# A change to a kernel

A Trainium2 kernel in raw Bass. Each change is traced through the code before it is run; then its result is given, and at the end why.

## The inputs

From the reference program:

~~~python
kernel_name = 'mk_gnn_ffn_d1_gnn_r64_75e456'
~~~

The reference program's inputs, by name, type and shape:

~~~text
x: float32 [10000, 1024]
src: int32 [5000]
dst: int32 [5000]
L0_gnn_rms_w: float32 [1024]
L0_gnn_W_down: float32 [1024, 256]
L0_gnn_Wl: float32 [256, 256]
L0_gnn_Wr: float32 [256, 256]
L0_gnn_att: float32 [4, 64]
L0_gnn_W_up: float32 [256, 1024]
L0_ffn_expert_tokens: float32 [8, 1024]
L0_ffn_W1: float32 [8, 1024, 64]
L0_ffn_b1: float32 [8, 64]
L0_ffn_W2: float32 [8, 64, 64]
L0_ffn_b2: float32 [8, 64]
L0_ffn_W3: float32 [8, 64, 1024]
L0_ffn_b3: float32 [8, 1024]
~~~

## The kernel

This version passes the check below. Parts that the changes do not touch are left out, as marked.

~~~python
from contextlib import ExitStack
import concourse.bass as bass
from concourse import mybir
N, D = 10000, 1024
E = 5000
HID, H = 256, 4
HD = HID // H
NE, EH = 8, 64
P, J = 125, 4
G = P * J
NG = N // G
KD = D // 128
KH = HID // 128
# ... lines 14 to 19 stand in the diff
LN_EPS, RMS_EPS = 1e-5, 1e-6
SLOPE = 0.2
TABLE = N + E // 2
CPG = NC // NG
MAPW = 100
HV = HID + H
# ... lines 26 to 30 left out
def wait(engine, sem, value):
    if isinstance(value, int) and value <= 0:
        return
    engine.wait_ge(sem, value)
def build(nc, x, src, dst, rms_w, w_down, wl, wr, att, w_up, tok, w1, b1, w2, b2, w3, b3, out):
    ctx = ExitStack()
    with ctx:
# ... lines 38 to 41 left out
        def run_of(at, *items):
            made = []
            for name, shape, dt in items:
                made.append(put(name, shape, dt, at))
                size = 2 if dt == BF16 else 4
                for n in shape[1:]:
                    size *= n
                at += (size + 31) // 32 * 32
            return (*made, at)
        def sem(name):
            return ctx.enter_context(nc.semaphore(name))
        psum = ctx.enter_context(nc.psum_tensor("psum", [128, 8 * HALF], F32))
        bank = [psum[:, HALF * i:HALF * (i + 1)] for i in range(8)]
        table = nc.dram_tensor("node_table", [TABLE, 2 * HID], F32)
# ... lines 56 to 67 left out
        (att_bc, stat, mv, var, rstd, nbias, tok_st, b3_hl, expand, at1) = run_of(
            at0,
            ("att_bc", [P, HID], F32), ("stat", [P, J, 12], F32), ("mv", [P, 2, J, 2], F32),
            ("var", [P, 2, J], F32), ("rstd", [P, 2, J], F32), ("nbias", [P, 2, J], F32),
            ("tok_st", [128, KD, 128], F32R), ("b3_hl", [2 * NE, D], F32R), ("expand", [NE, NE * EH], F32R))
        wup_hi, wup_lo, w1_hi, w1_lo, at2 = run_of(
# ... lines 74 to 78 left out
        w2_hi, w2_lo, w3_hi, w3_lo, at3 = run_of(
# ... lines 80 to 83 left out
        (ax, axn, axt_hi, axt_lo, ht_hi, ht_lo, trow, wd_hi, wd_lo, wlr_hi, wlr_lo, a_end) = run_of(
# ... lines 85 to 88 left out
            ("trow", [P, 2, J * 2 * HID], F32),
            ("wd_hi", [128, KD, HID], F32R), ("wd_lo", [128, KD, HID], F32R),
            ("wlr_hi", [128, KH, 2 * HID], F32R), ("wlr_lo", [128, KH, 2 * HID], F32R))
        wd_raw = put("wd_raw", [128, KD, HID], F32, a_end - 2 * KH * 2 * HID * 4 - KD * HID * 4)
        wlr_raw = put("wlr_raw", [128, KH, 2 * HID], F32, a_end - KH * 2 * HID * 4)
        (idx_rows, idx_f, tok_rows, b3_raw, b3_hi, b3_lo, expand_raw, own_rows, _) = run_of(
            at1,
            ("idx_rows", [NC, 3, P + 1], I32), ("idx_f", [NC, 3, P + 1], F32), ("tok_rows", [NE, D], F32),
            ("b3_raw", [2 * NE, D], F32), ("b3_hi", [2 * NE, D], F32R), ("b3_lo", [2 * NE, D], F32),
            ("expand_raw", [NE, NE * EH], F32), ("own_rows", [MAPW, N // MAPW], I32))
# ... lines 99 to 105 stand in the diff
        (smat, orow, tot, rden, psr, lsb, carry, _) = run_of(
            at4,
            ("smat", [P + 1, 2, CB, P], F32), ("orow", [P, 2, CB, HID], F32), ("tot", [P, CB, H], F32),
            ("rden", [P, CB, H], F32), ("psr", [P, 2, CB, H], F32), ("lsb", [NC, HV], F32), ("carry", [NC, HV], F32))
        (cx1, cxn, cxt_hi, cxt_lo, gl, h_hi, h_lo, agg, aggt_hi, aggt_lo, sc_t, w_t, score, beats, beats2, rank,
         wdup, c_end) = run_of(
            at3,
            ("cx1", [P, J, D], F32), ("cxn", [P, J, D], F32),
            ("cxt_hi", [128, 2, G], F32R), ("cxt_lo", [128, 2, G], F32R), ("gl", [128, MF, G], F32),
            ("h_hi", [128, MF, G], F32R), ("h_lo", [128, MF, G], F32R), ("agg", [P, J, HID], F32),
# ... lines 116 to 122 left out
        assert origin + max(a_end, b_end, c_end, at3) <= nc.sbuf_usable_end, (a_end, b_end, c_end)
        consts = sem("consts")
        raw_idx, raw_small, raw_wa, raw_wlr, raw_wc = (
            sem("raw_idx"), sem("raw_small"), sem("raw_wa"), sem("raw_wlr"), sem("raw_wc"))
        raw_dst_row, raw_w3 = sem("raw_dst_row"), sem("raw_w3")
        setup_v, setup_t, setup_s, setup_p = sem("setup_v"), sem("setup_t"), sem("setup_s"), sem("setup_p")
        first_loaded = [sem(f"first_loaded{j}") for j in range(J)]
        ax_loaded = [sem("ax_loaded0"), sem("ax_loaded1")]
        a_bn, a_aggr, a_var, a_rstd, a_nb = sem("a_bn"), sem("a_aggr"), sem("a_var"), sem("a_rstd"), sem("a_nb")
        a_xn, a_tp, a_hi, a_lo, a_mm = sem("a_xn"), sem("a_tp"), sem("a_hi"), sem("a_lo"), sem("a_mm")
# ... lines 133 to 146 stand in the diff
        rows_stored = [sem("rows_stored0"), sem("rows_stored1")]
        cx_loaded = [[sem(f"cx_loaded{par}_{j}") for j in range(J)] for par in range(2)]
        out_stored = [[sem(f"out_stored{par}_{j}") for j in range(J)] for par in range(2)]
        agg_loaded = sem("agg_loaded")
        c_tp, c_mm, c_atp, c_up, c_rs, c_w2, c_wtp, c_wx, c_w3 = (
            sem("c_tp"), sem("c_mm"), sem("c_atp"), sem("c_up"), sem("c_rs"), sem("c_w2"), sem("c_wtp"),
            sem("c_wx"), sem("c_w3"))
        c_hi, c_ahi, c_g1, c_h1hi, c_g2, c_h2hi, c_xn = (
            sem("c_hi"), sem("c_ahi"), sem("c_g1"), sem("c_h1hi"), sem("c_g2"), sem("c_h2hi"), sem("c_xn"))
        c_lo, c_alo, c_sc, c_h1lo, c_upv, c_w3v, c_rt, c_w, c_wt, c_wmul, c_h2lo = (
            sem("c_lo"), sem("c_alo"), sem("c_sc"), sem("c_h1lo"), sem("c_upv"), sem("c_w3v"), sem("c_rt"),
            sem("c_w"), sem("c_wt"), sem("c_wmul"), sem("c_h2lo"))
        c_h1lo_p = sem("c_h1lo_p")
        c_bn, c_aggr, c_var, c_rstd, c_nb = sem("c_bn"), sem("c_aggr"), sem("c_var"), sem("c_rstd"), sem("c_nb")
        turns, turns_p = sem("turns"), sem("turns_p")
        w3_split_s, w3_split_v = sem("w3_split_s"), sem("w3_split_v")
        x_g = x.rearrange("(g p j) d -> g p (j d)", p=P, j=J)
        out_g = out.rearrange("(g p j) d -> g p (j d)", p=P, j=J)
        t_g = table[0:N, :].rearrange("(g p j) d -> g p (j d)", p=P, j=J)
        t_half = table[:, :].rearrange("n (a d) -> (n a) d", a=2)
        t_edge = t_half[2 * N:2 * N + E, :].rearrange("(c p) d -> p c d", p=P)
        T_A, H_A, X_A = bank[0:4], bank[4:6], bank[6:8]
        ACC, T_C, Y = bank[0:4], bank[4:6], bank[6:8]
        UP_BANK = [Y[1]] * 5 + [Y[0], Y[1], Y[0]]
        DOWN_BANK = [ACC[0], ACC[1], Y[1], Y[0], ACC[2], ACC[3], Y[0], Y[1]]
# ... lines 172 to 179 stand in the diff
                body(par, par)
            with engine.Fori(1, last // 2 - 1) as i:
                for par in range(2):
                    body(2 * i + par, par)
            for par in range(2):
                body(last - 2 + par, par)
# ... lines 186 to 190 left out
        def _(sp):
            def load_x(g, par):
                wait(sp, a_xn, J * (g - 1))
                sp.dma_start(ax[0:SPLIT, par, :], x_g[g, 0:SPLIT, :]).then_inc(ax_loaded[par], 16)
                sp.dma_start(ax[SPLIT:P, par, :], x_g[g, SPLIT:P, :]).then_inc(ax_loaded[par], 16)
            for j in range(J):
                for rows in (slice(0, SPLIT), slice(SPLIT, P)):
                    sp.dma_start(ax[rows, 0, D * j:D * (j + 1)], x_g[0, rows, D * j:D * (j + 1)]
                                 ).then_inc(first_loaded[j], 16)
            sp.dma_start(wd_raw[:, :, :], w_down.rearrange("(k p) n -> p k n", p=128)).then_inc(raw_wa, 16)
            sp.dma_start(rmsw[:, :], rms_w.rearrange("(k p) -> p k", p=128),
                         allow_slow_non_contiguous=True).then_inc(raw_wa, 16)
            load_x(1, 1)
            sp.dma_start(wlr_raw[:, :, 0:HID], wl.rearrange("(k p) n -> p k n", p=128)).then_inc(raw_wlr, 16)
            sp.dma_start(wlr_raw[:, :, HID:], wr.rearrange("(k p) n -> p k n", p=128)).then_inc(raw_wlr, 16)
# ... lines 206 to 211 left out
            sp.dma_start(idx_rows[0:NC - 1, 2, 0:P],
                         dst[1:1 + (NC - 1) * P].rearrange("(c p) -> c p", p=P)).then_inc(raw_idx, 16)
            sp.dma_start(idx_rows[NC - 1:NC, 2, 0:P - 1],
                         dst[1 + (NC - 1) * P:E].rearrange("(c p) -> c p", c=1)).then_inc(raw_idx, 16)
# ... lines 216 to 218 left out
            sp.dma_start(att_bc[:, :], att.rearrange("h d -> (h d)").partition_broadcast(P)).then_inc(raw_small, 16)
# ... lines 220 to 223 left out
            def body(g, par):
                if has(g, 2):
                    load_x(g + 2, par)
            pairs(sp, body)
            sp.wait_ge(map_put, 16 * (1 + NC))
            sp.dma_start(from_idx[:, :, :],
                         where_from[0:N, :].rearrange("(g p j) a -> p g (j a)", p=P, j=J)).then_inc(map_loaded, 16)
# ... lines 231 to 233 left out
            for k in range(KD):
                sp.dma_start(w1_raw[:, k, :].rearrange("p (e h) -> p e h", e=NE),
                             w1[:, 128 * k:128 * (k + 1), :].rearrange("e p h -> p e h")).then_inc(raw_wc, 16)
            for par in range(2):
                sp.wait_ge(t_stored[par], 32 * (NG // 2))
# ... lines 239 to 248 stand in the diff
            sp.wait_ge(b_scan, 2)
            for q in range(2):
                sp.dma_start(max_t[:, q, :],
                             max_row[2 * q:2 * q + 2, :].rearrange("h (c p) -> h c p", p=P)).then_inc(b_rows, 16)
            def load_cx(g, par, j):
                for rows in (slice(0, SPLIT), slice(SPLIT, P)):
                    sp.dma_start(cx[par][rows, j, :], x_g[g, rows, D * j:D * (j + 1)]
                                 ).then_inc(cx_loaded[par][j], 16)
            sp.wait_ge(b_lsb, 2)
            sp.dma_start(xls[P:P + 1, :, :], carry[:, :]).then_inc(carry_put, 16)
            for j in range(J):
                load_cx(0, 0, j)
            def store_rows(b, par):
                sp.wait_ge(b_out, b + 1)
                sp.dma_start(t_edge[:, bass.ds(CB * b, CB), :], orow[:, par, :, :]).then_inc(rows_stored[par], 16)
            with sp.Fori(0, NB // 2) as i:
                for par in range(2):
                    store_rows(2 * i + par, par)
            for par in range(2):
                sp.wait_ge(rows_stored[par], 16 * (NB // 2))
# ... lines 269 to 294 left out
        def _(pool):
            pool.memset(idx_rows[:, :, :], -1)
            pool.memset(tok_st[:, :, :].bitcast(F32), 0.0)
            pool.memset(ident[:, :], 0.0).then_inc(consts, 1)
# ... lines 299 to 308 left out
            pool.iota(scat_idx[:, 0:1], [[0, 1]], base=N, channel_multiplier=1).then_inc(setup_p, 1)
# ... lines 310 to 321 left out
            pool.dma_start(where_from[0:N, :].rearrange("(p i) a -> p (i a)", p=MAPW), own_rows[:, :]
# ... lines 323 to 326 left out
            def body(g, par):
                if has(g, 2):
                    rstd_a(g + 2, par)
                if isinstance(g, int) and g == 0:
                    pool.wait_ge(setup_v, 9)
                pool.wait_ge(map_put, 16 * (CPG * g + 1))
                pool.sem_inc(turns_p, 1)
                pool.tensor_copy(idx_now[:, 0:CPG], scat_idx[:, bass.ds(CPG * g, CPG)])
                pool.tensor_copy(row_now[:, :], row_of_edge[:, bass.ds(CPG * g, CPG)]).then_inc(map_copied, 1)
                pool.wait_ge(map_copied, g + 1)
                pool.sem_inc(turns_p, 1)
                for q in range(CPG):
                    pool.wait_ge(map_put, 16 * (CPG * g + q + 1))
                    pool.sem_inc(turns_p, 1)
                    pool.indirect_dma_start(
                        out=where_from[:, :], out_offset=bass.IndirectOffsetOnAxis(ap=idx_now[:, q:q + 1], axis=0),
                        in_=row_now[:, q:q + 1], in_offset=None).then_inc(map_put, 16)
            rstd_a(0, 0)
            rstd_a(1, 1)
            pairs(pool, body)
# ... lines 347 to 368 stand in the diff
                pool.tensor_tensor(lo[:, :, :], raw[:, :, :], hi[:, :, :].bitcast(F32), ALU.subtract
                                   ).then_inc(w1_split_p, 1)
            for b in range(NB):
                pool.wait_ge(b_scaled, b + 1)
                rows = xld[:, CB * b:CB * (b + 1), :].rearrange("p c (h d) -> p c h d", h=H)
                pool.tensor_tensor(rows, rows,
                                   psr[:, b % 2, :, :].unsqueeze(3)
                                   .broadcast_to([P, CB, H, HD]), ALU.mult).then_inc(b_self, 1)
            pool.wait_ge(b_out, NB)
            pool.memset(w2_raw[:, :, :], 0.0).then_inc(consts, 1)
            def gather_rows(g):
                pool.tensor_copy(idx_now[:, :], from_idx[:, bass.ds(g, 1), :].rearrange("p g j -> p (g j)")
# ... lines 381 to 383 left out
                for j in range(J):
                    pool.indirect_dma_start(
                        out=agg[:, j, :], out_offset=None, in_=t_half,
                        in_offset=bass.IndirectOffsetOnAxis(ap=idx_now[:, j:j + 1], axis=0)
# ... lines 388 to 392 left out
            for par in range(2):
                pool.wait_ge(rows_stored[par], 16 * (NB // 2))
# ... lines 395 to 404 left out
                    pool.wait_ge(c_h1hi, MF * g + m + 1)
                    pool.tensor_tensor(h_lo[:, m, :], gl[:, m, :], h_hi[:, m, :].bitcast(F32),
                                       ALU.subtract).then_inc(c_h1lo_p, 1)
                if has(g, 1):
                    rstd_c(g + 1, 1 - par)
# ... lines 410 to 422 stand in the diff
                act.activation(axn[:, par, j, :], ax[:, par, D * j:D * (j + 1)], ACT.Identity,
                               bias=nbias[:, par, j:j + 1], scale=rstd[:, par, j:j + 1]).then_inc(a_xn, 1)
            def high(g, k):
                t = KD * g + k
                act.wait_ge(a_tp, t + 1)
                wait(act, a_mm, t - 3)
                act.activation(axt_hi[:, k % 4, :], T_A[k % 4][:, 0:G], ACT.Copy).then_inc(a_hi, 1)
            def body(g, par):
                norms = {5: (0,), 6: (1,), 7: (2, 3)} if isinstance(g, int) and g == 0 else {j + 2: (j,) for j in range(J)}
                for k in range(2, KD):
                    high(g, k)
                    for j in norms.get(k, ()):
                        if has(g, 1):
                            norm(g + 1, 1 - par, j)
                    if k == 5 and has(g, -2):
                        store_table(g - 2, par)
                for m in range(KH):
                    act.wait_ge(a_mm, KD * (g + 1))
                    wait(act, a_lr, J * (g - 1))
                    act.activation(ht_hi[:, par, m, :], H_A[m][:, 0:G], ACT.Copy).then_inc(a_hhi, 1)
                if has(g, -1):
                    empty_lr(g - 1, 1 - par, 0)
                if has(g, 1):
                    high(g + 1, 0)
                    high(g + 1, 1)
                if has(g, -1):
                    empty_lr(g - 1, 1 - par, 2)
            def empty_lr(g, par, j):
                act.wait_ge(a_lr, J * g + j + 1)
                wait(act, t_stored[par], 16 * (g - par))
                act.activation(trow[:, par, 2 * HID * j:2 * HID * (j + 1)], X_A[0][0:P, :],
                               ACT.Copy).then_inc(a_ev_s, 1)
            def store_table(g, par):
                act.wait_ge(a_ev_s, 2 * (g + 1))
                act.wait_ge(a_ev_v, 2 * (g + 1))
                act.dma_start(t_g[g, 0:SPLIT, :], trow[0:SPLIT, par, :]).then_inc(t_stored[par], 16)
                act.dma_start(t_g[g, SPLIT:P, :], trow[SPLIT:P, par, :]).then_inc(t_stored[par], 16)
            for j in range(J):
# ... lines 461 to 467 stand in the diff
            empty_lr(NG - 1, 1, 2)
            store_table(NG - 1, 1)
# ... lines 470 to 488 stand in the diff
                act.wait_ge(c_atp, KH * g + m + 1)
                wait(act, c_up, 8 * g)
                act.activation(aggt_hi[:, m, :], T_C[m][:, 0:G], ACT.Copy).then_inc(c_ahi, 1)
            def norm_c(g, par):
                for j in range(J):
                    act.wait_ge(c_nb, g + 1)
                    wait(act, c_tp, KD * g)
                    act.activation(cxn[:, j, :], cx[par][:, j, :], ACT.Identity,
                                   bias=nbias[:, par, j:j + 1], scale=rstd[:, par, j:j + 1]).then_inc(c_xn, 1)
            def high_x(g, k):
                t = KD * g + k
                act.wait_ge(c_tp, t + 1)
                wait(act, c_mm, t - 1)
                act.activation(cxt_hi[:, k % 2, :], T_C[k % 2][:, 0:G], ACT.Copy).then_inc(c_hi, 1)
            def gelu1(g, m):
                act.wait_ge(c_mm, KD * (g + 1))
                wait(act, c_h2lo, W2P * (g - 1) + m + 2)
                act.activation(gl[:, m, :], ACC[m][:, 0:G], ACT.Gelu, bias=b1c[:, m:m + 1]).then_inc(c_g1, 1)
                act.wait_ge(c_g1, MF * g + m + 1)
                wait(act, c_w3, 8 * g)
                act.activation(h_hi[:, m, :], gl[:, m, :], ACT.Copy).then_inc(c_h1hi, 1)
# ... lines 510 to 512 left out
            def high2(g, step):
                m, rows = WEIGHTING[step]
                act.wait_ge(c_wmul, W2P * g + step + 1)
                act.activation(h_hi[:, m, rows], gl[:, m, rows], ACT.Copy).then_inc(c_h2hi, 1)
            def body_c(g, par):
                for k in range(2, KD):
                    high_x(g, k)
                    if isinstance(g, int) and g == 0:
                        if k == 2:
                            act.wait_ge(raw_w3, 16 * 3)
                            act.activation(w2_hi[:, :, :], w2_raw[:, :, :], ACT.Copy).then_inc(w3_split_s, 1)
# ... lines 524 to 548 left out
        def _(dve):
# ... lines 550 to 553 left out
            def moments(g, par, bn_sem, aggr_sem, var_sem, scale, shift):
                dve.wait_ge(bn_sem, 8 * (g + 1))
                dve.sem_inc(turns, 1)
                for j in range(J):
                    last = dve.bn_aggr(mv[:, par, j, :], stat[:, j, :])
                last.then_inc(aggr_sem, 1)
                dve.wait_ge(aggr_sem, g + 1)
                dve.tensor_scalar(var[:, par, :], mv[:, par, :, 1], scale, shift, ALU.mult, ALU.add
                                  ).then_inc(var_sem, 1)
            def bias_of(g, par, rstd_sem, nb_sem):
                dve.wait_ge(rstd_sem, g + 1)
                dve.scalar_tensor_tensor(nbias[:, par, :], mv[:, par, :, 0], -1.0, rstd[:, par, :],
                                         ALU.mult, ALU.mult).then_inc(nb_sem, 1)
            def moments_a(g, par):
                moments(g, par, a_bn, a_aggr, a_var, 1.0 + RMS_EPS, LN_EPS * RMS_EPS)
            def bn_a(g, par, piece):
# ... lines 570 to 572 left out
                elif piece == 0:
                    dve.wait_ge(ax_loaded[par], 16 * (g + par))
                    wait(dve, a_aggr, g)
                bn(g, par, piece, ax[:, par, D * (piece // 2):D * (piece // 2 + 1)], a_bn)
            for piece in range(8):
                bn_a(0, 0, piece)
            moments_a(0, 0)
            bias_of(0, 0, a_rstd, a_nb)
            def low(g, k):
# ... lines 582 to 594 stand in the diff
                dve.wait_ge(setup_t, 1)
                dve.tensor_scalar(src_idx[:, :], X_A[0][0:P, 0:NC], 2.0, None, ALU.mult)
                dve.tensor_copy(dst_idx[:, :], X_A[0][0:P, NC:2 * NC])
                dve.tensor_copy(dst_col[:, :], X_A[0][0:P + 1, NC:2 * NC])
                dve.tensor_copy(dst_next_col[:, :], X_A[0][0:P, 2 * NC:3 * NC]).then_inc(setup_v, 1)
# ... lines 600 to 605 left out
                dve.tensor_scalar(fresh_c[:, :], fresh_c[:, :], FAR, None, ALU.mult)
                dve.tensor_tensor(dst_next_col[:, :], dst_next_col[:, :], dst_col[0:P, :],
                                  ALU.is_equal).then_inc(setup_v, 1)
                dve.tensor_scalar(eq_last[:, :], dst_col[0:P, :], -1.0, trash[:, 0:1], ALU.mult, ALU.add
                                  ).then_inc(setup_v, 1)
                dve.wait_ge(setup_v, 7)
                dve.tensor_tensor(dst_next_col[:, :], dst_next_col[:, :], eq_last[:, :],
                                  ALU.mult).then_inc(setup_v, 1)
                dve.wait_ge(setup_v, 8)
                dve.tensor_tensor(scat_idx[:, :], dst_col[0:P, :], dst_next_col[:, :], ALU.add
                                  ).then_inc(setup_v, 1)
            def experts_setup():
# ... lines 618 to 623 left out
                dve.tensor_scalar(dup_rest[:, :], dup_mask[:, :], -1.0, 1.0, ALU.mult, ALU.add)
# ... lines 625 to 630 left out
                dve.tensor_scalar(b3_lo[:, :], b3_lo[:, :], dup_rest[:, 0:1], None, ALU.mult).then_inc(b_split_v, 1)
                dve.wait_ge(b_split_v, 2)
                dve.scalar_tensor_tensor(b3_hl[:, :], b3_hi[:, :].bitcast(F32), dup_mask[:, 0:1], b3_lo[:, :],
                                         ALU.mult, ALU.add).then_inc(setup_v, 1)
            def empty_lr(g, par, j):
                dve.wait_ge(a_lr, J * g + j + 1)
                wait(dve, t_stored[par], 16 * (g - par))
                dve.tensor_copy(trow[:, par, 2 * HID * j:2 * HID * (j + 1)], X_A[1][0:P, :]).then_inc(a_ev_v, 1)
            def body(g, par):
                at_start = isinstance(g, int) and g == 0
                for k in range(2, KD):
                    low(g, k)
                    if at_start:
                        if k == 2:
                            for piece in range(8):
                                bn_a(1, 1, piece)
                            moments_a(1, 1)
# ... lines 648 to 654 stand in the diff
                            for piece in range(3 * (k - 5), min(3 * (k - 4), 8)):
                                bn_a(2, 0, piece)
                    elif has(g, 2):
                        bn_a(g + 2, par, k - 2)
                        if k >= 6:
                            bn_a(g + 2, par, k)
                for m in range(KH):
                    dve.wait_ge(a_hhi, KH * g + m + 1)
                    dve.tensor_tensor(ht_lo[:, par, m, :], H_A[m][:, 0:G],
                                      ht_hi[:, par, m, :].bitcast(F32), ALU.subtract).then_inc(a_hlo, 1)
                if has(g, 1):
                    low(g + 1, 0)
                if has(g, -1):
                    empty_lr(g - 1, 1 - par, 1)
                if has(g, 2):
                    moments_a(g + 2, par)
                if has(g, 1):
                    low(g + 1, 1)
                if has(g, 2):
                    bias_of(g + 2, par, a_rstd, a_nb)
                if has(g, -1):
                    empty_lr(g - 1, 1 - par, 3)
                if at_start:
                    dve.wait_ge(raw_small, 16 * 6)
                    indices_setup()
                    experts_setup()
            pairs(dve, body)
# ... lines 682 to 720 stand in the diff
                dve.wait_ge(b_max_t, q + 1)
                dve.tensor_copy(max_t[:, q, :], bank[q][0:2 * NC, 0:P]).then_inc(b_max, 1)
            dve.wait_ge(raw_dst_row, 16)
            dve.tensor_tensor(eq_last[:, :], dst_col[0:P, :], dst_row[0:P, P - 1:E:P], ALU.is_equal
                              ).then_inc(b_mask, 1)
            dve.scalar_tensor_tensor(earlier[:, 1:NC], dst_row[0:NC, P - 1:E - P:P], last_of_chunk[:, 0:1],
                                     earlier[:, 1:NC], ALU.is_equal, ALU.mult).then_inc(b_mask, 1)
            dve.wait_ge(b_zsel, 1)
            dve.wait_ge(b_mask, 1)
            dve.tensor_copy(zmat[:, :, :].rearrange("p a b -> p (a b)")[:, 0:NC * NC:NC + 1], eq_last[:, :]
                            ).then_inc(b_mask, 1)
            dve.wait_ge(b_fresh, 16 * H + 1)
            dve.wait_ge(b_rows, 32)
            dve.tensor_tensor_scan(max_row[:, :], fresh[:, 0:E], max_row[:, :], FAR, ALU.add, ALU.max
                                   ).then_inc(b_scan, 1)
            dve.wait_ge(b_scan, 1)
            dve.tensor_tensor_scan(max_row[:, ::-1], fresh[:, E:0:-1], max_row[:, ::-1], FAR, ALU.add, ALU.max
                                   ).then_inc(b_scan, 1)
            for kind in range(2):
                dve.wait_ge(b_back, 2)
                dve.tensor_tensor(pe_pair[:, kind, :, :], pe_pair[:, kind, :, :],
                                  bank[2][0:P, 0:H * NC].rearrange("p (h c) -> p h c", h=H),
                                  ALU.subtract).then_inc(b_max, 1)
            dve.wait_ge(b_max, 5)
            dve.tensor_copy(tot[:, :, :], pe_pair[:, 0, :, 0:CB]).then_inc(b_max, 1)
            dve.wait_ge(b_exp, 1)
            dve.tensor_copy(xls[0:P, :, HID:HV], pexp[:, 0, :, :].rearrange("p h c -> p c h"))
            def weigh(b, par):
                rows = xls[0:P, bass.ds(CB * b, CB), 0:HID].rearrange("p c (h d) -> p c h d", h=H)
                dve.tensor_tensor(rows, rows,
                                  pexp[:, 0, :, bass.ds(CB * b, CB)].rearrange("p h c -> p c h").unsqueeze(3)
                                  .broadcast_to([P, CB, H, HD]), ALU.mult).then_inc(b_v, 1)
# ... lines 753 to 755 left out
            def same_segment(b, par):
                wait(dve, b_num, b - 1)
# ... lines 758 to 764 left out
            dve.tensor_copy(lsb[:, :], bank[3][0:NC, 0:HV]).then_inc(b_lsb, 1)
            dve.wait_ge(b_l, 2)
            dve.tensor_copy(carry[:, :], bank[4][0:NC, 0:HV]).then_inc(b_lsb, 1)
            def finish(b, par):
# ... lines 769 to 776 left out
                wait(dve, b_self, b - 1)
                dve.tensor_tensor(psr[:, par, :, :], own, rden[:, :, :], ALU.mult).then_inc(b_scaled, 1)
                wait(dve, rows_stored[par], 8 * (b - par))
                dve.tensor_tensor(
                    orow[:, par, :, :].rearrange("p q (h d) -> p q h d", h=H),
                    sums[:, :, 0:HID].rearrange("p q (h d) -> p q h d", h=H),
                    rden[:, :, :].unsqueeze(3).broadcast_to([P, CB, H, HD]), ALU.mult).then_inc(b_den, 1)
            def add_own(b, par):
                dve.wait_ge(b_den, 3 * b + 3)
                dve.wait_ge(b_self, b + 1)
                dve.tensor_tensor(orow[:, par, :, :], orow[:, par, :, :], xld[:, bass.ds(CB * b, CB), :],
                                  ALU.add).then_inc(b_out, 1)
# ... lines 789 to 808 left out
            def residual(g, par, u, y):
# ... lines 810 to 814 left out
                dve.tensor_tensor(piece, piece, y[0:P, :], ALU.add).then_inc(c_upv, 1)
            def bn_c(g, par, u):
                if u == 0:
                    wait(dve, c_aggr, g)
# ... lines 819 to 826 left out
            def low2(g, step):
                m, rows = WEIGHTING[step]
# ... lines 829 to 831 left out
            def weight(g, step):
                m, rows = WEIGHTING[step]
# ... lines 834 to 837 left out
            def route(g):
# ... lines 839 to 842 left out
                dve.tensor_tensor(score[:, :, :], score[:, :, :], parts[:, :, NE:2 * NE], ALU.add).then_inc(c_rt, 1)
# ... lines 844 to 856 left out
                dve.tensor_reduce(rank[:, :, :], beats[:, :, :, :], AX.X, ALU.add).then_inc(c_w, 1)
# ... lines 858 to 861 left out
            def weights_t(g):
                dve.wait_ge(c_wtp, g + 1)
                wait(dve, c_w3, 8 * g)
                dve.tensor_copy(w_t[:, :], T_C[1][0:2 * NE, 0:G]).then_inc(c_wt, 1)
            def result(g, par, u):
# ... lines 867 to 869 left out
                dve.tensor_tensor(piece, piece, DOWN_BANK[u][0:P, :], ALU.add).then_inc(c_w3v, 1)
            def body_c(g, par):
# ... lines 872 to 894 left out
                wait(dve, c_rs, g)
# ... lines 896 to 943 left out
        def _(pe):
# ... lines 945 to 948 left out
            def small_setup():
                pe.wait_ge(setup_v, 3)
                for n in range(3):
                    last = pe.transpose(X_A[0][0:P + 1, NC * n:NC * (n + 1)], idx_f[:, n, :], ident[0:NC, 0:NC])
                last.then_inc(setup_t, 1)
                pe.wait_ge(raw_small, 16 * 6)
                for k in range(KD):
                    last = pe.transpose(X_A[1][:, NE * k:NE * (k + 1)], tok_rows[:, 128 * k:128 * (k + 1)],
                                        ident[0:NE, 0:NE])
                last.then_inc(setup_t, 1)
            def turn(g, par, k):
                t = KD * g + k
                wait(pe, a_lo, t - 3)
                if k == 0:
                    pe.wait_ge(a_xn, J * (g + 1))
                for j in range(J):
                    last = pe.transpose(T_A[k % 4][:, P * j:P * (j + 1)], axn[:, par, j, 128 * k:128 * (k + 1)],
                                        ident[0:P, 0:P])
                last.then_inc(a_tp, 1)
            def left_right(g, par, j):
# ... lines 969 to 972 left out
                wait(pe, a_ev_s if j % 2 == 0 else a_ev_v, 2 * g + j // 2)
                for m in range(KH):
                    rows = slice(P * j, P * (j + 1))
                    last = product(X_A[j % 2][0:P, :], (ht_hi[:, par, m, rows], ht_lo[:, par, m, rows]),
                                   (wlr_hi[:, m, :], wlr_lo[:, m, :]), m == 0, m == KH - 1)
                last.then_inc(a_lr, 1)
            def body(g, par):
                for k in range(KD):
                    if k + 2 < KD:
                        turn(g, par, k + 2)
                    pe.wait_ge(a_lo, KD * g + k + 1)
                    if k == 0:
                        wait(pe, a_hlo, KH * g)
                    for m in range(KH):
                        cols = slice(128 * m, 128 * (m + 1))
                        last = product(H_A[m][:, 0:G], (wd_hi[:, k, cols], wd_lo[:, k, cols]),
                                       (axt_hi[:, k % 4, :], axt_lo[:, k % 4, :]), k == 0, k == KD - 1)
                    last.then_inc(a_mm, 1)
                for j in range(J):
                    if has(g, -1):
                        left_right(g - 1, 1 - par, j)
                    if j < 2 and has(g, 1):
                        turn(g + 1, 1 - par, j)
                if isinstance(g, int) and g == 0:
                    small_setup()
            pe.wait_ge(consts, 2)
            turn(0, 0, 0)
            turn(0, 0, 1)
            pe.wait_ge(setup_v, 1)
# ... lines 1002 to 1022 stand in the diff
                             ident[0:P, 0:P]).then_inc(b_max_t, 1)
            pe.wait_ge(b_rows, 64)
            for q in range(2):
                pe.transpose(bank[2][0:P, 2 * NC * q:2 * NC * (q + 1)], max_t[:, q, :],
                             ident[0:2 * NC, 0:2 * NC]).then_inc(b_back, 1)
            pe.wait_ge(b_mask, 3)
            for c in range(NC):
                pe.wait_ge(b_v, c // CB + 1)
                last = pe.matmul(bank[3][0:NC, 0:HV], zmat[:, c, :], xls[0:P, c, :], start=c == 0,
                                 stop=c == NC - 1, skip_group_check=True)
            last.then_inc(b_l, 1)
            pe.wait_ge(b_lsb, 1)
            pe.matmul(bank[4][0:NC, 0:HV], earlier[:, :], lsb[:, :], start=True, stop=True,
                      skip_group_check=True).then_inc(b_l, 1)
            def segment_sums(b, par):
                pe.wait_ge(b_sb, b + 1)
                wait(pe, b_out, b - 1)
                for q in range(CB):
                    last = pe.matmul(bank[4 * par + q][0:P, 0:HV], smat[:, par, q, :],
                                     xls[:, bass.ds(CB * b + q, 1), :].rearrange("p c d -> p (c d)"),
                                     start=True, stop=True, skip_group_check=True)
                last.then_inc(b_num, 1)
# ... lines 1045 to 1050 left out
            def turn_c(g, k):
# ... lines 1052 to 1054 left out
                else:
                    wait(pe, c_wmul, W2P * g - 1 + k)
# ... lines 1057 to 1060 left out
                for j in range(J):
                    last = pe.transpose(T_C[k % 2][:, P * j:P * (j + 1)], cxn[:, j, 128 * k:128 * (k + 1)],
                                        ident[0:P, 0:P])
                last.then_inc(c_tp, 1)
            def turn_agg(g, m):
                if m == 0:
                    pe.wait_ge(agg_loaded, 16 * J * (g + 1))
                wait(pe, c_wmul, W2P * (g - 1) - 1 + m)
                for j in range(J):
                    last = pe.transpose(T_C[m][:, P * j:P * (j + 1)], agg[:, j, 128 * m:128 * (m + 1)],
                                        ident[0:P, 0:P])
                last.then_inc(c_atp, 1)
            def up(g, u, y):
                j, n = u // 2, u % 2
                for m in range(KH):
                    rows, cols = slice(P * j, P * (j + 1)), slice(HALF * n, HALF * (n + 1))
                    last = product(y[0:P, :], (aggt_hi[:, m, rows], aggt_lo[:, m, rows]),
                                   (wup_hi[:, m, cols], wup_lo[:, m, cols]), m == 0, m == KH - 1)
                last.then_inc(c_up, 1)
            def next_up(g, u):
                if u == 0:
                    pe.wait_ge(c_alo, KH * (g + 1))
                    wait(pe, c_w3v, 8 * (g - 1))
# ... lines 1084 to 1088 left out
            def hidden1(g, k):
                pe.wait_ge(c_lo, KD * g + k + 1)
                if k == 0:
                    wait(pe, c_w3v, 8 * g - 2)
# ... lines 1093 to 1096 left out
                if k == 0:
                    wait(pe, c_w3v, 8 * g - 1)
                pe.matmul(Y[0][:, 0:G], tok_st[:, k, :], cxt_hi[:, k % 2, :], start=k == 0, stop=False,
                          skip_group_check=True)
                pe.matmul(Y[0][:, 0:G], tok_st[:, k, :], cxt_lo[:, k % 2, :], start=False, stop=k == KD - 1,
                          skip_group_check=True).then_inc(c_mm, 1)
            def score_rows(g):
                pe.wait_ge(c_sc, g + 1)
                for j in range(J):
                    last = pe.transpose(T_C[0][0:P, 128 * j:128 * (j + 1)], sc_t[:, P * j:P * (j + 1)],
                                        ident[:, :])
                last.then_inc(c_rs, 1)
# ... lines 1109 to 1117 left out
            def weights_rows(g):
                pe.wait_ge(c_w, 3 * (g + 1))
                for j in range(J):
                    last = pe.transpose(T_C[1][0:2 * NE, P * j:P * (j + 1)],
                                        wdup[:, j, :, :].rearrange("p a e -> p (a e)"), ident[0:P, 0:P])
                last.then_inc(c_wtp, 1)
            def spread(g, m):
# ... lines 1125 to 1128 left out
                pe.matmul(T_C[m % 2][:, 0:G], expand[:, 128 * m:128 * (m + 1)], w_t[0:NE, :], start=True,
                          stop=True, skip_group_check=True).then_inc(c_wx, 1)
# ... lines 1131 to 1141 left out
            def down_part(g, u, m):
                j, n = u // 2, u % 2
                rows, cols = slice(P * j, P * (j + 1)), slice(HALF * n, HALF * (n + 1))
                last = product(DOWN_BANK[u][0:P, :], (h_hi[:, m, rows], h_lo[:, m, rows]),
                               (w3_hi[:, m, cols], w3_lo[:, m, cols]), False, m == MF - 1)
                if m == MF - 1:
                    last.then_inc(c_w3, 1)
# ... lines 1149 to 1194 left out
            for u in range(8):
                wait(pe, c_upv, u - 1)
# ... lines 1197 to 1218 left out
~~~

## The check

Each version is built for the chip and then run in the instruction-level simulator with its race detector on. The run must end, and the outputs must be finite and agree with the reference within bounds. A version can fail by a data race, a semaphore race, a deadlock, NaN or inf, wrong values, a read of memory that it has not written, or a refusal by the build. The simulator fills memory that was never written with NaN and refuses most reads of bytes that still belong to an earlier tile.

## Change 1, to the kernel above

~~~diff
--- before.py
+++ after.py
@@ -14,6 +14,9 @@
 MF = NE * EH // 128
 HALF = 512
 NC = E // P
+CG = 2
+NBG = NC // CG
+TD = 4
 CB = 4
 NB = NC // CB
 SPLIT = 112
@@ -99,7 +102,7 @@
         xls, xld, dst_row, at4 = run_of(
             at2, ("xls", [P + 1, NC, HV], F32), ("xld", [P, NC, HID], F32), ("dst_row", [P + 1, E], I32))
         td, msg, at5 = run_of(
-            at4, ("td", [P, 2, CB, 2 * HID], F32), ("msg", [P, 2, 2 * CB, HID], F32))
+            at4, ("td", [P, TD, CG, 2 * HID], F32), ("msg", [P, 2, 2, CG, HID], F32))
         fresh, b_end = run_of(at5, ("fresh", [H, E + 8], BF16))
         max_row, max_t, zmat, _ = run_of(
             at4, ("max_row", [H, E], F32), ("max_t", [NC * 2, 2, P], F32), ("zmat", [P, NC, NC], F32))
@@ -133,14 +136,15 @@
         a_hhi, a_hlo, a_lr = sem("a_hhi"), sem("a_hlo"), sem("a_lr")
         a_ev_s, a_ev_v = sem("a_ev_s"), sem("a_ev_v")
         t_stored = [sem("t_stored0"), sem("t_stored1")]
-        gathered = [sem("gathered0"), sem("gathered1")]
+        gathered = [sem(f"gathered{t}") for t in range(TD)]
         b_split_s, b_split_v, b_fresh = sem("b_split_s"), sem("b_split_v"), sem("b_fresh")
-        b_add, b_xld, b_leak, b_mul, b_red = sem("b_add"), sem("b_xld"), sem("b_leak"), sem("b_mul"), sem("b_red")
+        b_xld, b_leak, b_mul, b_red = sem("b_xld"), sem("b_leak"), sem("b_mul"), sem("b_red")
         b_max, b_max_t, b_rows, b_scan, b_back, b_exp = (
             sem("b_max"), sem("b_max_t"), sem("b_rows"), sem("b_scan"), sem("b_back"), sem("b_exp"))
         b_zsel, b_v, b_z, b_l, b_lsb = sem("b_zsel"), sem("b_v"), sem("b_z"), sem("b_l"), sem("b_lsb")
         b_sb, b_num, b_den, b_self, b_out = sem("b_sb"), sem("b_num"), sem("b_den"), sem("b_self"), sem("b_out")
         b_scaled = sem("b_scaled")
+        wd_split = sem("wd_split")
         b_sum, b_slope = sem("b_sum"), sem("b_slope")
         b_mask, carry_put, w1_split_p = sem("b_mask"), sem("carry_put"), sem("w1_split_p")
         map_copied, map_put, map_loaded = sem("map_copied"), sem("map_put"), sem("map_loaded")
@@ -172,8 +176,18 @@
         W2P = MF + 1
         KU = 4
         WEIGHTING = [(0, slice(0, G // 2)), (0, slice(G // 2, G))] + [(m, slice(0, G)) for m in range(1, MF)]
-        def own_sums(par):
-            return psum[0:P, CB * HID * par:CB * HID * (par + 1)].rearrange("p (c d) -> p c d", c=CB)
+        def messages(par):
+            return psum[0:P, 2 * CG * HID * par:2 * CG * HID * (par + 1)].rearrange(
+                "p (k c d) -> p k c d", k=2, c=CG)
+        def batches_of_gathers(engine, body):
+            for t in range(TD):
+                body(t, t)
+            with engine.Fori(1, NBG // TD) as i:
+                for t in range(TD):
+                    body(TD * i + t, t)
+        FILL = 2 * CG * 16
+        def wait_gathered(engine, b, t):
+            wait(engine, gathered[t], FILL // TD * (b - t) + FILL)
         block = ctx.enter_context(nc.Block())
         def pairs(engine, body, last=NG):
             for par in range(2):
@@ -239,10 +253,10 @@
             for h in range(H):
                 sp.dma_start(fresh[h:h + 1, 0:E].rearrange("h (c p) -> h c p", p=P), fresh_c[:, :]
                              ).then_inc(b_fresh, 16)
-            sp.wait_ge(b_add, NB - 4)
+            sp.wait_ge(b_sum, NBG - 8)
             sp.dma_start(dst_row[:, :], dst.partition_broadcast(P + 1)).then_inc(raw_dst_row, 16)
             sp.wait_ge(b_max, 3)
-            sp.wait_ge(b_xld, NB)
+            sp.wait_ge(b_xld, NBG)
             for q in range(2):
                 sp.dma_start(max_row[2 * q:2 * q + 2, :].rearrange("h (c p) -> h c p", p=P),
                              max_t[:, q, :]).then_inc(b_rows, 16)
@@ -347,22 +361,22 @@
             for par in range(2):
                 pool.wait_ge(t_stored[par], 32 * (NG // 2))
             pool.wait_ge(setup_v, 9)
-            for b in range(NB):
-                if b >= 2:
-                    pool.wait_ge(b_add, b - 1)
-                    pool.wait_ge(b_xld, b - 1)
-                    pool.wait_ge(b_sum, b - 1)
-                for q in range(CB):
-                    c = CB * b + q
+            for b in range(NBG):
+                t = b % TD
+                if b >= TD:
+                    pool.wait_ge(b_xld, b - TD + 1)
+                    pool.wait_ge(b_sum, b - TD + 1)
+                for q in range(CG):
+                    c = CG * b + q
                     pool.indirect_dma_start(
                         out=xls[0:P, c, 0:HID], out_offset=None, in_=t_half[0:2 * N, :],
                         in_offset=bass.IndirectOffsetOnAxis(ap=src_idx[:, c:c + 1], axis=0)
-                    ).then_inc(gathered[b % 2], 16)
+                    ).then_inc(gathered[t], 16)
                     pool.indirect_dma_start(
-                        out=td[:, b % 2, q, :], out_offset=None, in_=table[0:N, :],
+                        out=td[:, t, q, :], out_offset=None, in_=table[0:N, :],
                         in_offset=bass.IndirectOffsetOnAxis(ap=dst_idx[:, c:c + 1], axis=0)
-                    ).then_inc(gathered[b % 2], 16)
-            pool.wait_ge(b_red, 2 * NB)
+                    ).then_inc(gathered[t], 16)
+            pool.wait_ge(b_red, 2 * NBG)
             pool.memset(zmat[:, :, :], 0.0).then_inc(b_zsel, 1)
             for n, (lo, raw, hi) in enumerate(((wup_lo, wup_raw, wup_hi), (w1_lo, w1_raw, w1_hi))):
                 pool.wait_ge(b_split_s, n + 1)
@@ -410,13 +424,6 @@
             pairs(pool, body_c)
         @block.scalar
         def _(act):
-            def split_weights():
-                act.wait_ge(raw_wa, 16 * 2)
-                for k in range(KD):
-                    last = act.activation(wd_hi[:, k, :], wd_raw[:, k, :], ACT.Copy, scale=rmsw[:, k:k + 1])
-                last.then_inc(setup_s, 1)
-                act.wait_ge(raw_wlr, 16 * 2)
-                act.activation(wlr_hi[:, :, :], wlr_raw[:, :, :], ACT.Copy).then_inc(setup_s, 1)
             def norm(g, par, j):
                 act.wait_ge(a_nb, g + 1)
                 wait(act, a_tp, KD * (g - 1))
@@ -461,7 +468,8 @@
                 norm(0, 0, j)
             high(0, 0)
             high(0, 1)
-            split_weights()
+            act.wait_ge(raw_wlr, 16 * 2)
+            act.activation(wlr_hi[:, :, :], wlr_raw[:, :, :], ACT.Copy).then_inc(setup_s, 1)
             pairs(act, body)
             store_table(NG - 2, 0)
             empty_lr(NG - 1, 1, 0)
@@ -470,19 +478,13 @@
             act.wait_ge(raw_wc, 16 * (1 + KD))
             act.activation(wup_hi[:, :, :], wup_raw[:, :, :], ACT.Copy).then_inc(b_split_s, 1)
             act.activation(w1_hi[:, :, :], w1_raw[:, :, :], ACT.Copy).then_inc(b_split_s, 1)
-            def body_b(b, par):
-                fills = 2 * CB * 16
-                act.wait_ge(gathered[par], fills // 2 * (b - par) + fills)
-                act.activation(xld[:, bass.ds(CB * b, CB), :], td[:, par, :, 0:HID], ACT.Copy).then_inc(b_xld, 1)
+            def body_b(b, t):
+                wait_gathered(act, b, t)
+                act.activation(xld[:, bass.ds(CG * b, CG), :], td[:, t, :, 0:HID], ACT.Copy).then_inc(b_xld, 1)
                 act.wait_ge(b_sum, b + 1)
                 wait(act, b_red, 2 * (b - 1))
-                act.activation(msg[:, par, CB:2 * CB, :], own_sums(par), ACT.Copy, scale=SLOPE
-                               ).then_inc(b_slope, 1)
-            body_b(0, 0)
-            body_b(1, 1)
-            with act.Fori(1, NB // 2) as i:
-                for par in range(2):
-                    body_b(2 * i + par, par)
+                act.activation(msg[:, t % 2, :, :, :], messages(t % 2), ACT.Copy, scale=SLOPE).then_inc(b_slope, 1)
+            batches_of_gathers(act, body_b)
             act.wait_ge(b_max, 6)
             act.activation(pexp[:, :, :, :], pe_pair[:, :, :, :], ACT.Exp).then_inc(b_exp, 1)
             def split_agg(m, g):
@@ -582,13 +584,17 @@
                 dve.wait_ge(a_hi, KD * g + k + 1)
                 dve.tensor_tensor(axt_lo[:, k % 4, :], T_A[k % 4][:, 0:G], axt_hi[:, k % 4, :].bitcast(F32),
                                   ALU.subtract).then_inc(a_lo, 1)
-            low(0, 0)
-            low(0, 1)
-            dve.wait_ge(setup_s, 1)
+            dve.wait_ge(raw_wa, 16 * 2)
             for k in range(KD):
+                dve.tensor_scalar(wd_hi[:, k, :], wd_raw[:, k, :], rmsw[:, k:k + 1], None, ALU.mult
+                                  ).then_inc(wd_split, 1)
+            for k in range(KD):
+                dve.wait_ge(wd_split, k + 1)
                 last = dve.scalar_tensor_tensor(wd_lo[:, k, :], wd_raw[:, k, :], rmsw[:, k:k + 1],
                                                 wd_hi[:, k, :].bitcast(F32), ALU.mult, ALU.subtract)
             last.then_inc(setup_v, 1)
+            low(0, 0)
+            low(0, 1)
             def indices_setup():
                 dve.wait_ge(raw_idx, 16 * 5)
                 dve.tensor_copy(idx_f[:, :, :], idx_rows[:, :, :]).then_inc(setup_v, 1)
@@ -648,7 +654,7 @@
                         elif k == 3:
                             bias_of(1, 1, a_rstd, a_nb)
                         elif k == 4:
-                            dve.wait_ge(setup_s, 2)
+                            dve.wait_ge(setup_s, 1)
                             dve.tensor_tensor(wlr_lo[:, :, :], wlr_raw[:, :, :], wlr_hi[:, :, :].bitcast(F32),
                                               ALU.subtract).then_inc(setup_v, 1)
                         else:
@@ -682,39 +688,23 @@
             empty_lr(NG - 1, 1, 1)
             empty_lr(NG - 1, 1, 3)
             dve.memset(fresh[:, E:E + 8], 0.0).then_inc(b_fresh, 1)
-            def add_messages(b, par):
-                fills = 2 * CB * 16
-                dve.wait_ge(gathered[par], fills // 2 * (b - par) + fills)
-                wait(dve, b_red, 2 * (b - 1))
-                dve.tensor_tensor(msg[:, par, 0:CB, :], xls[0:P, bass.ds(CB * b, CB), 0:HID],
-                                  td[:, par, :, HID:2 * HID], ALU.add).then_inc(b_add, 1)
-            def sum_scores(b, par):
-                dve.wait_ge(b_add, b + 1)
-                dve.scalar_tensor_tensor(msg[:, par, 0:CB, :], msg[:, par, 0:CB, :], SLOPE, msg[:, par, 0:CB, :],
-                                         ALU.mult, ALU.max).then_inc(b_leak, 1)
+            def sum_scores(b, t):
+                par = t % 2
                 dve.wait_ge(b_slope, b + 1)
-                dve.tensor_tensor(msg[:, par, CB:2 * CB, :], own_sums(par), msg[:, par, CB:2 * CB, :], ALU.max
+                dve.tensor_tensor(msg[:, par, :, :, :], messages(par), msg[:, par, :, :, :], ALU.max
                                   ).then_inc(b_leak, 1)
-                dve.wait_ge(b_leak, 2 * b + 2)
-                dve.tensor_tensor(msg[:, par, :, :], msg[:, par, :, :],
-                                  att_bc[:, :].unsqueeze(1).broadcast_to([P, 2 * CB, HID]),
+                dve.wait_ge(b_leak, b + 1)
+                rows = msg[:, par, :, :, :].rearrange("p k c d -> p (k c) d")
+                dve.tensor_tensor(rows, rows, att_bc[:, :].unsqueeze(1).broadcast_to([P, 2 * CG, HID]),
                                   ALU.mult).then_inc(b_mul, 1)
                 dve.wait_ge(b_mul, b + 1)
                 for kind in range(2):
                     dve.tensor_reduce(
-                        pe_pair[:, kind, :, bass.ds(CB * b, CB)].rearrange("p h c -> p c h"),
-                        msg[:, par, CB * kind:CB * (kind + 1), :].rearrange("p c (h d) -> p c h d", h=H),
+                        pe_pair[:, kind, :, bass.ds(CG * b, CG)].rearrange("p h c -> p c h"),
+                        msg[:, par, kind, :, :].rearrange("p c (h d) -> p c h d", h=H),
                         AX.X, ALU.add).then_inc(b_red, 1)
-            add_messages(0, 0)
-            add_messages(1, 1)
-            sum_scores(0, 0)
-            with dve.Fori(1, NB // 2) as i:
-                add_messages(2 * i, 0)
-                sum_scores(2 * i - 1, 1)
-                add_messages(2 * i + 1, 1)
-                sum_scores(2 * i, 0)
-            sum_scores(NB - 1, 1)
-            dve.wait_ge(b_red, 2 * NB)
+            batches_of_gathers(dve, sum_scores)
+            dve.wait_ge(b_red, 2 * NBG)
             dve.tensor_tensor(pexp[:, 0, :, :], pe_pair[:, 0, :, :], pe_pair[:, 1, :, :], ALU.max
                               ).then_inc(b_max, 1)
             for q in range(2):
@@ -1002,21 +992,16 @@
             pairs(pe, body)
             for j in range(J):
                 left_right(NG - 1, 1, j)
-            def own_messages(b, par):
-                fills = 2 * CB * 16
-                pe.wait_ge(gathered[par], fills // 2 * (b - par) + fills)
-                wait(pe, b_leak, 2 * (b - 1))
-                for q in range(0, CB, 2):
-                    for side in range(2):
-                        last = pe.matmul(bank[2 * par + q // 2][0:P, :], ident[0:P, 0:P],
-                                         td[:, par, q:q + 2, HID * side:HID * (side + 1)],
-                                         start=side == 0, stop=side == 1, skip_group_check=True)
+            def add_rows(b, t):
+                wait_gathered(pe, b, t)
+                wait(pe, b_leak, b - 1)
+                ahead = (xls[0:P, bass.ds(CG * b, CG), 0:HID], td[:, t, :, 0:HID])
+                for kind in range(2):
+                    for n, rows in enumerate((ahead[kind], td[:, t, :, HID:2 * HID])):
+                        last = pe.matmul(bank[2 * (t % 2) + kind][0:P, :], ident[0:P, 0:P], rows,
+                                         start=n == 0, stop=n == 1, skip_group_check=True)
                 last.then_inc(b_sum, 1)
-            own_messages(0, 0)
-            own_messages(1, 1)
-            with pe.Fori(1, NB // 2) as i:
-                for par in range(2):
-                    own_messages(2 * i + par, par)
+            batches_of_gathers(pe, add_rows)
             pe.wait_ge(b_max, 1)
             for q in range(2):
                 pe.transpose(bank[q][0:2 * NC, 0:P], pexp[:, 0, 2 * q:2 * q + 2, :].rearrange("p h c -> p (h c)"),
~~~

### Trace

1. Hunks in order.
- Constants: `CG = 2`, `NBG = NC // CG` = 20, `TD = 4`.
- Layout: `td` becomes [P, 4, 2, 512] and `msg` becomes [P, 2, 2, 2, 256]. `at5` follows them, and `fresh` starts at `at5`.
- Semaphores: four `gathered`, no `b_add`, new `wd_split`.
- Helpers: `messages(par)` (banks 0-1 or 2-3), `batches_of_gathers`, `FILL`, `wait_gathered`.
- SP: `b_sum` at `NBG - 8` before `dst_row`, and `b_xld` at `NBG` before `max_row`.
- Pool: 20 gather batches into `td[:, t]` and `xls`, then the `zmat` memset after `b_red` 40.
- ACT: `split_weights` is removed, the `wlr_hi` copy is kept, and `body_b` handles both kinds.
- DVE: `wd_hi` and `wd_lo` are split there, the `setup_s` wait drops to 1, and `sum_scores` reads both kinds from PSUM.
- PE: `add_rows` forms both sums in PSUM.

2. Loop trips. `batches_of_gathers` runs b = 0..3 in Python. `Fori(1, 5)` with `TD * i + t` then gives 4..19, which is 20 batches. `FILL` is 2*2*16 = 64. `wait_gathered` asks for 16*(b-t)+64: 64 for b=1, 192 for b=9 (t=1), 320 for b=19 (t=3). Each slot receives four DMAs of 16 per fill, so the third fill ends at 192 and the fifth at 320. The counts agree.

3. Can a later fill meet an earlier wait on `gathered[t]`? For b >= 4, Pool waits `b_xld` and `b_sum` at `b - TD + 1`. At b=4 both are 1, so ACT and PE have each passed their wait for batch 0. At b=19 both are 16, covering batch 15. DVE no longer waits on `gathered`. Those two waits also protect the `td` slot from being overwritten while ACT or PE reads it. This closes.

4. PSUM reuse. For t=0, PE writes `bank[0]` and `bank[1]`, 512 columns each. `messages(0)` covers columns 0:1024, the same two banks, in order k, c, d. Kind 0 is the `xls` left row plus the `td` right half, and kind 1 is both `td` halves. Each bank has its own start/stop pair, so neither start clears a group that is still open in the other bank. At b=2 PE waits `b_leak` 1, meaning DVE has read batch 0; at b=19 it waits 18, covering batches 0..17. DVE had waited `b_slope`, so ACT's read is finished too. ACT and DVE on one batch are ordered by `b_slope`. No bank conflict arises.

5. `msg` reuse. ACT waits `b_red` at 2*(b-1): 2 at b=2 and 36 at b=19, covering the reductions through batch b-2. On DVE the max, multiply and reduce are separated by `b_leak` b+1 and `b_mul` b+1, each incremented once per batch. The Trainium skill's VectorE page says that DRAIN does not make a same-engine read-after-write safe, and these waits supply the ordering. The max has one PSUM input and one SBUF input, so only one tensor comes from PSUM. The reduction takes [125, 2, 4, 64] to [125, 2, 4], matching the `pe_pair` slice. This closes.

6. Weight split on DVE. `wd_raw` lies at `a_end` minus 8192 (wlr pair) minus 8192, which is `wd_lo`. Each `wd_lo` slice is therefore written in place, after `wd_hi[:, k, :]` was made and `wd_split` k+1 was awaited. PE waits `setup_v` 1, which follows both. `setup_s` now receives one printed increment, for `wlr_hi`, and DVE waits for 1. SP issues the raw loads without depending on `low(0, 0)`, so moving the two `low` calls later creates no cycle. Part of `left_right` is left out; the printed counts are consistent.

7. The moved SP wait. `b_sum` 12 means PE completed batch 11, for which it needed `b_leak` 10. DVE and ACT are therefore past their first phase before `dst_row` is loaded. For `max_row`, `b_max` 3 follows `b_red` 40, hence every `b_sum` and all PE reads of `td`; `b_xld` 20 covers ACT's reads. This closes.

8. Byte layout from `at4`:
- `td`: 4*2*512*4 = 16384, as before (2*4*512*4).
- `msg`: 2*2*2*256*4 = 8192, before 2*8*256*4 = 16384.
- `at5` moves from `at4` + 32768 to `at4` + 24576.
- `fresh` [4, 5008] BF16 is 10016 bytes, now at 24576..34592 on partitions 0..3.

The total shrinks, so space is no concern. Does another buffer that shares `at4` reach the new `fresh`?

9. The other run at `at4`, `("max_row", [H, E], F32), ("max_t", ...), ("zmat", [P, NC, NC], F32)`: `max_row` is 20000 bytes, `max_t` 1000 rounded to 1024, `zmat` 40*40*4 = 6400. `zmat` lies at 21024..27424 on partitions 0..124. Before the change `fresh` began at 32768, beyond that end. Now 24576..27424 is shared on partitions 0..3: 2848 bytes, elements 0..1423 of each `fresh` row. The third run (`smat` to `carry`) takes 4000 + 8192 plus small items, about 15 KB, and does not reach `fresh`.

10. Are the two lives disjoint? SP writes `fresh[h:h + 1, 0:E]` by four DMAs incrementing `b_fresh`, before its `b_sum` wait. DVE reads `fresh` in both scans, after `dve.wait_ge(b_fresh, 16 * H + 1)`. Pool runs `pool.memset(zmat[:, :, :], 0.0)` after `pool.wait_ge(b_red, 2 * NBG)`. DVE's `b_red` increments all precede its `b_fresh` wait. SP does not wait for those DMAs before going on, and the printed Pool waits do not include `b_fresh`. Here those waits do not show the DMAs complete, so nothing printed orders the `fresh` DMA writes against the memset on the shared bytes. Two unordered writers meet there.

11. Even if the DMAs finish first, the memset zeroes elements 0..1423. DVE then writes `eq_last` on the `zmat` diagonal, stride 41 words, some of it inside `fresh`, and scans afterwards because it waited for `b_zsel`. If a DMA lands last instead, `zmat` is spoiled for the `bank[3]` matmul. Neither order is harmless, because the two contents are both needed.

12. Ranking. The gather ring, PSUM rotation, `msg` ring and weight split close. The overlay fault is present on every schedule. It appears first as unordered writes by SP's `fresh` DMAs and Pool's `zmat` memset, in the middle phase. Forecast: the race detector reports a data race on the bytes that `fresh` and `zmat` now share.

Verdict before the run: it fails with a data race (chance of passing: 4 in 100).

### Result

The version failed with a data race.

~~~text
RaceCondition: Single-core race (core 0)
WRITE(zmat_123) without proper synchronization with prior op WRITE(fresh_120) that updates b_fresh to 17, but this WRITE only waited on b_fresh >= 0. The prior op is SDMA packets on HWDGE queue of SP (qSPDynamicHW) engines 0,1,2,3,4,5,6,7,8,9 (#71 on engine 0).
Prior Instruction I-240 :  SP DMACopy wait:S[t_stored1]>=320 out=[dt.bfloat16@fresh_120_set:[[5008, 1], [125, 40], [1, 125]]] in=[dt.bfloat16@fresh_c_71_set:[[125, 40], [1, 1], [1, 125]]] queue=qSPDynamicHW mode=Copy oob_is_err=True cce_op=AluOpType.bypass single_packet=False ant_dge_precooked=False  update:S[b_fresh]+=16
Current Instruction I-1063 :  PL Memset wait:S[b_red]>=40 out=[dt.float32@zmat_123_set:[[1600, 125], [1, 1600]]] mode=Const constant=0  update:S[b_zsel]++1
~~~

## Trying a fix

Steps 8 to 10 found this. Prior I-240 is SP's last `fresh` DMA (`b_fresh` to 17, counting DVE's memset); current I-1063 is Pool's `zmat` memset, gated only by `b_red` 40. Disjoint bytes are needed, since both contents stay live; a wait would leave the overwrite.

~~~diff
--- before.py
+++ after.py
@@ -104,7 +104,7 @@
         td, msg, at5 = run_of(
             at4, ("td", [P, TD, CG, 2 * HID], F32), ("msg", [P, 2, 2, CG, HID], F32))
-        fresh, b_end = run_of(at5, ("fresh", [H, E + 8], BF16))
-        max_row, max_t, zmat, _ = run_of(
+        max_row, max_t, zmat, zmat_end = run_of(
             at4, ("max_row", [H, E], F32), ("max_t", [NC * 2, 2, P], F32), ("zmat", [P, NC, NC], F32))
+        fresh, b_end = run_of(max(at5, zmat_end), ("fresh", [H, E + 8], BF16))
         (smat, orow, tot, rden, psr, lsb, carry, _) = run_of(
             at4,
~~~

`fresh` now starts at `at4` + 27424, past both `msg` and `zmat`, and ends at 37440, below its end of 42784 in the kernel that passed, so the space assert holds. The `smat` run stays below it. The printed loads into the last phase follow `b_lsb` 2, hence both scans. What remains is a tenant in a left-out line, or a value fault in the new sums or weight split that the race hid. Chance of passing: 88 in 100.

The patched version passed the check.

The pass confirms that disjoint bytes end the race; the patched version was not run on a chip. It cures the fault and adds no wait. It gives up 2848 bytes of the space saved and nothing else of the change.

"SP's last `fresh` DMA" is false: 1 from DVE's memset and 16 make 17, so it is the first of four; the last would reach 65. Of the printed loads, `w1_raw` comes before `b_lsb` 2; `load_cx` follows it. The place of `w1_raw` is in left-out lines, so only the pass clears it of `fresh`.

## Why change 1 failed

The rule that decides is in the code and the message: a write by one engine over the write of a DMA that another engine issued needs a wait that covers it. Before the change the old `msg` of 16384 bytes put `fresh` at `at4` + 32768, past the end of `zmat`, so none was needed.

On a chip either order loses contents that are read later: the memset wipes part of `fresh`, or a DMA writes over part of `zmat`. Whether the outputs would then leave the bounds was not shown. The Trainium skill's DMA page gives the full semaphore count as the proof that data landed.

The trace in hindsight. Steps 8 to 10 decided it. Recounted and holding: 64, 192 and 320 on `gathered`, `b_leak` 18, `b_red` 36 and `b_xld` 16 at b=19, 2848 bytes, 1424 elements, stride 41.

Step 11's account of leaked maxima and a spoiled matmul was not run; the result shows the race alone. Step 6 leaned on left-out `left_right` lines. Its DVE weight split, and the gather, PSUM and `msg` rings, stay unchanged in the patched version, which settles them for the simulator.

To carry over. When a buffer in a hand-laid run changes size, recompute the start of everything placed after it and compare the bytes with every other run that can reach them, including who writes each shared byte and which wait separates the lives.
